# Linear-attention block followed by a routed mixture of gated experts

A Trainium2 kernel in raw Bass, and a series of changes to it. Each change is traced through the code, then its result is given.

The kernel runs in phases: attention with layer normalisation and residual, a softmax router, a search for routing limits, and the expert feed-forward. In the first two phases `run_slots` pipelines 16 token tiles, each of 4 × 128 tokens, so that a slot serves an `ahead`, a `front` and a `back` tile over two buffer sets indexed by `u`. The tensor engine writes products and transposes to PSUM, the scalar engine evacuates many of them and evaluates table functions, the vector engine does statistics and elementwise work, and GpSimd keeps results and forms low-order parts. Each engine has its own instruction stream, and only counted semaphores order one against another. `start_semaphores` starts those in `sems` at `ONE`, so a wait for increments totalling n is written `ONE + n`.

## The inputs

The reference program's inputs, by name, type and shape:

~~~text
L0_attn_x: float32 [16, 512, 128]
L0_attn_Wq: float32 [128, 128]
L0_attn_Wk: float32 [128, 128]
L0_attn_Wv: float32 [128, 128]
L0_attn_Wp: float32 [128, 128]
L0_attn_bp: float32 [128]
L0_attn_conv_w: float32 [128, 3]
L0_attn_conv_b: float32 [128]
L0_ffn_Wr: float32 [128, 64]
L0_ffn_br: float32 [64]
L0_ffn_Wup: float32 [64, 128, 32]
L0_ffn_bup: float32 [64, 32]
L0_ffn_Wgate: float32 [64, 128, 32]
L0_ffn_bgate: float32 [64, 32]
L0_ffn_Wdown: float32 [64, 32, 128]
L0_ffn_bdown: float32 [64, 128]
~~~

## The kernel

This version passes the check below. Parts that the changes do not touch are left out, as marked.

~~~python
from contextlib import ExitStack
import concourse.bass as bass
from concourse import mybir
F32 = mybir.dt.float32
F32R = mybir.dt.float32r
I32 = mybir.dt.int32
ALU = mybir.AluOpType
ACT = mybir.ActivationFunctionType
AX_X = mybir.AxisListType.X
P = 128
BATCH, SEQ = 16, 512
TOK = BATCH * SEQ
TT = SEQ // P
NT = TOK // P
HEADS, HD = 16, 8
E, H = 64, 32
CH = E * H // P
EPC = P // H
GROUP, KEEP = 64, 16
NG = TOK // GROUP
BUDGET = NG * KEEP
HALF = TOK // 2
HB = BATCH // 2
LN_EPS = 1e-5
DEN_EPS = 1e-6
SAMPLE = HALF // 4
LEVELS = (1.0 / E, 1.25 / E)
LEVEL_ROUNDS = 4
SPREAD = 0.025
SLACK = 40.0
ROUNDS = 1
CHUNK = 32
FOUND = HALF // CHUNK * 8
RUN = 256
WG = 2 * RUN // GROUP
ROUND = float(1 << 23)
ABOVE = 1e6
C_ID, C_BLOCK, C_ONES, C_PAIR, C_IOTA, C_TRI, C_HEAD, C_SEL = 0, 128, 256, 384, 512, 640, 704, 720
C_END = C_SEL + CH * P
V_CONV, V_CONVB, V_BUP, V_BGATE = 0, 3, 4, 4 + CH
V_END = 4 + 2 * CH
ONE = 1
def start_semaphores(nc, sems, zeros=()):
    with nc.Block() as block:
        @block.vector
        def _(dve):
            for s in zeros:
                dve.sem_clear(s)
        @block.sync
        def _(sp):
            for s in sems[0::3]:
                sp.sem_clear(s)
                sp.sem_inc(s, ONE)
        @block.scalar
        def _(act):
            for s in sems[1::3]:
                act.sem_clear(s)
                act.sem_inc(s, ONE)
        @block.tensor
        def _(pe):
            for s in sems[2::3]:
                pe.sem_clear(s)
                pe.sem_inc(s, ONE)
def fold_statistics(dve, st, tmp, mean, chain):
    dve.tensor_tensor(tmp[:, 0, :], st[:, :, 1], st[:, :, 4], ALU.add).then_inc(chain, 1)
    dve.tensor_tensor(tmp[:, 1, :], st[:, :, 1], st[:, :, 4], ALU.subtract).then_inc(chain, 1)
    dve.tensor_tensor(tmp[:, 2, :], st[:, :, 2], st[:, :, 5], ALU.add).then_inc(chain, 1)
    dve.wait_ge(chain, ONE + 3)
    dve.tensor_scalar(mean[:, :], tmp[:, 0, :], 0.5, None, ALU.mult).then_inc(chain, 1)
    dve.tensor_tensor(tmp[:, 3, :], tmp[:, 1, :], tmp[:, 1, :], ALU.mult).then_inc(chain, 1)
    dve.wait_ge(chain, ONE + 5)
    dve.scalar_tensor_tensor(tmp[:, 4, :], tmp[:, 3, :], P / 4.0, tmp[:, 2, :], ALU.mult, ALU.add).then_inc(chain, 1)
def run_slots(eng, slot):
    n = BATCH // 2
    slot((0, 0), None, None)
    slot((0, 1), (0, 0), None)
    with eng.Fori(0, n - 1) as i:
        slot((i + 1, 0), (i, 1), (i, 0))
        slot((i + 1, 1), (i + 1, 0), (i, 1))
    slot(None, (n - 1, 1), (n - 1, 0))
    slot(None, None, (n - 1, 1))
def attention_phase(nc, x, wqT, wkvT, wpT, bp, cst, par, xres, st):
    sems = []
    with ExitStack() as ctx:
        def sb(name, shape, dt=F32):
            return ctx.enter_context(nc.sbuf_tensor(name, shape, dt))
        def sb2(name, shape, dt=F32):
            return [sb(f"{name}{u}", shape, dt) for u in range(2)]
        def ps2(name, shape):
            return [ctx.enter_context(nc.psum_tensor(f"{name}{u}", shape, F32)) for u in range(2)]
        def sem(name):
            sems.append(ctx.enter_context(nc.semaphore(name)))
            return sems[-1]
        def sem2(name):
            return [sem(f"{name}{u}") for u in range(2)]
# ... lines 96 to 98 left out
        bp_sb = sb("bp_sb", [1, SEQ])
        rstd = sb("rstd", [P, NT])
        std = sb("std", [P, NT])
        tmp = sb("tmp", [P, 5, NT])
        mean = sb("mean", [P, NT])
        x2s = sb2("x2s", [P, TT, P])
        bst = sb2("bst", [P, TT, 6])
        stat = sb2("stat", [P, 2, TT])
        xn = sb2("xn", [P, TT, P])
        xnT = sb2("xnT", [P, SEQ + 2])
        eq = sb2("eq", [P, SEQ])
        rq = sb2("rq", [P, SEQ])
        ek = sb2("ek", [P, TT, P])
        rk = sb2("rk", [P, TT, P])
        qT = sb2("qT", [P, SEQ])
        kk = sb2("kk", [P, TT, P])
        v1 = sb2("v1", [P, TT, P + 1])
        loc0 = sb2("loc0", [P, SEQ])
        loc1 = sb2("loc1", [P, SEQ])
        loc2 = sb2("loc2", [P, SEQ])
        kvs = sb2("kvs", [P, P + HEADS])
        den = sb2("den", [P, TT, HEADS])
        rden = sb2("rden", [P, TT, HEADS])
        att = sb2("att", [P, TT, P])
        yT = sb2("yT", [P, SEQ])
        psT = ps2("psT", [P, SEQ])
        psQ = ps2("psQ", [P, SEQ])
        psKV = ps2("psKV", [P, TT, 2 * P])
        x_in = [sem(f"x_in{k}") for k in range(4)]
        w_in = sem("w_in")
        bn1_done = sem("bn1_done")
        st2_done = sem2("st2_done")
        var_done = sem("var_done")
        x2_kept = sem2("x2_kept")
        std_done = sem("std_done")
        rstd_done = sem("rstd_done")
        pads_done = sem("pads_done")
        stat_done = sem2("stat_done")
        xn_ready = sem2("xn_ready")
        xT_ps = sem2("xT_ps")
        xnT_ready = sem2("xnT_ready")
        q_ps = sem2("q_ps")
        kv_ps = sem2("kv_ps")
        q_act = sem2("q_act")
        kv_act = sem2("kv_act")
        loc0_ready = sem2("loc0_ready")
        loc1_ready = sem2("loc1_ready")
        loc2_ready = sem2("loc2_ready")
        q_ready = sem2("q_ready")
# ... lines 148 to 156 left out
        o_ps = sem2("o_ps")
        x2_ready = sem2("x2_ready")
        bn2_done = sem2("bn2_done")
        NX = 4
        start_semaphores(nc, sems)
        block = ctx.enter_context(nc.Block())
        @block.sync
        def _(sp):
            xt = x.rearrange("b (j p) d -> p (b j) d", p=P)
            for k in range(NX):
                n = NT // NX
                sp.dma_start(xres[:, k * n:(k + 1) * n, :], xt[:, k * n:(k + 1) * n, :]).then_inc(x_in[k], 16)
        @block.gpsimd
        def _(pool):
            for u in range(2):
                pool.memset(xnT[u][:, 0:1], 0.0).then_inc(pads_done, 1)
                pool.memset(xnT[u][:, SEQ + 1:SEQ + 2], 0.0).then_inc(pads_done, 1)
                pool.memset(v1[u][:, :, P:P + 1], 1.0).then_inc(pads_done, 1)
            with pool.Fori(0, BATCH // 2) as i:
                for u in range(2):
                    pool.wait_ge(x2_ready[u], ONE + i + 1)
                    pool.tensor_copy(xres[:, bass.ds((2 * i + u) * TT, TT), :], x2s[u][:, :, :]).then_inc(x2_kept[u], 1)
        @block.scalar
        def _(act):
            for dst, src in ((wq_sb[:, :], wqT), (wkv_sb[:, :], wkvT), (wp_sb[:, :], wpT), (bp_sb[:, :], bp)):
                act.dma_start(dst, src).then_inc(w_in, 16)
            act.wait_ge(var_done, ONE + 6)
            act.activation(std[:, :], tmp[:, 4, :], ACT.Sqrt, bias=par[:, V_END:V_END + 1],
                           scale=1.0 / P).then_inc(std_done, 1)
            act.wait_ge(pads_done, ONE + 6)
            def slot(ahead, front, back):
                if front:
                    i, u = front
                    act.wait_ge(xT_ps[u], ONE + i + 1)
                    act.wait_ge(loc2_ready[u], ONE + i)
                    act.activation(xnT[u][:, 1:SEQ + 1], psT[u][:, :], ACT.Copy).then_inc(xnT_ready[u], 1)
                    act.wait_ge(q_ps[u], ONE + i + 1)
                    act.wait_ge(q_ready[u], ONE + i)
                    act.activation(eq[u][:, :], psQ[u][:, :], ACT.Exp).then_inc(q_act[u], 1)
                    act.activation(rq[u][:, :], psQ[u][:, :], ACT.Relu).then_inc(q_act[u], 1)
                    act.wait_ge(kv_ps[u], ONE + i + 1)
                    act.wait_ge(k_ready[u], ONE + i)
                    act.activation(ek[u][:, :, :], psKV[u][:, :, 0:P], ACT.Exp).then_inc(kv_act[u], 1)
                    act.activation(rk[u][:, :, :], psKV[u][:, :, 0:P], ACT.Relu).then_inc(kv_act[u], 1)
                    act.wait_ge(kvs_ps[u], ONE + i)
                    act.activation(v1[u][:, :, 0:P], psKV[u][:, :, P:2 * P], ACT.Copy).then_inc(kv_act[u], 1)
                    act.wait_ge(xnT_ready[u], ONE + i + 1)
                    act.wait_ge(loc1_ready[u], ONE + i)
                    act.activation(loc0[u][:, :], xnT[u][:, 1:SEQ + 1], ACT.Identity,
                                   bias=par[:, V_CONVB:V_CONVB + 1],
                                   scale=par[:, V_CONV + 1:V_CONV + 2]).then_inc(loc0_ready[u], 1)
            run_slots(act, slot)
        @block.tensor
        def _(pe):
            pe.wait_ge(w_in, ONE + 64)
            def turn_rows(i, u):
                pe.wait_ge(xn_ready[u], ONE + TT * i + TT)
                pe.wait_ge(y_ready[u], ONE + i)
                for j in range(TT):
                    mm = pe.transpose(psT[u][:, j * P:(j + 1) * P], xn[u][:, j, :], cst[:, C_ID:C_ID + P])
                mm.then_inc(xT_ps[u], 1)
            def query(i, u):
                pe.wait_ge(xnT_ready[u], ONE + i + 1)
# ... lines 220 to 222 left out
            def key_value(i, u):
                pe.wait_ge(at_ready[u], ONE + i)
                for j in range(TT):
                    mm = pe.matmul(psKV[u][:, j, :], xnT[u][:, 1 + j * P:1 + (j + 1) * P], wkv_sb[:, :],
                                   start=True, stop=True)
                mm.then_inc(kv_ps[u], 1)
            def states(i, u):
                pe.wait_ge(k_ready[u], ONE + i + 1)
                pe.wait_ge(kv_act[u], ONE + 3 * i + 3)
                for j in range(TT):
                    mm = pe.matmul(psKV[u][:, 0, 0:P + 1], kk[u][:, j, :], v1[u][:, j, :],
                                   start=(j == 0), stop=(j == TT - 1))
                mm.then_inc(kvs_ps[u], 1)
            def attend(i, u):
                pe.wait_ge(kvs_ready[u], ONE + 2 * i + 2)
                pe.wait_ge(q_ready[u], ONE + i + 1)
                for j in range(TT):
                    mm = pe.matmul(psKV[u][:, j, 0:P + HEADS], qT[u][:, j * P:(j + 1) * P], kvs[u][:, :],
                                   start=True, stop=True)
                mm.then_inc(at_ps[u], 1)
            def turn_attention(i, u):
                pe.wait_ge(at_ready[u], ONE + i + 1)
                for j in range(TT):
                    mm = pe.transpose(psT[u][:, j * P:(j + 1) * P], att[u][:, j, :], cst[:, C_ID:C_ID + P])
                mm.then_inc(aT_ps[u], 1)
            def project(i, u):
                pe.wait_ge(y_ready[u], ONE + i + 1)
                for j in range(TT):
                    mm = pe.matmul(psQ[u][:, j * P:(j + 1) * P], yT[u][:, j * P:(j + 1) * P], wp_sb[:, :],
                                   start=False, stop=(j == TT - 1))
                mm.then_inc(o_ps[u], 1)
            def slot(ahead, front, back):
                if front:
                    turn_rows(*front)
                if back:
                    states(*back)
                    i, u = back
                    pe.wait_ge(q_act[u], ONE + 2 * i + 2)
                    pe.matmul(psQ[u][:, :], cst[0:1, C_ONES:C_ONES + P], bp_sb[:, :], start=True, stop=False)
                if front:
                    query(*front)
                if back:
                    attend(*back)
                if front:
                    key_value(*front)
                if back:
                    turn_attention(*back)
                    project(*back)
            run_slots(pe, slot)
        @block.vector
        def _(dve):
            for k in range(NX):
                dve.wait_ge(x_in[k], ONE + 16)
                for t in range(k * NT // NX, (k + 1) * NT // NX):
                    dve.bn_stats(st[:, t, :], xres[:, t, :]).then_inc(bn1_done, 1)
            dve.wait_ge(bn1_done, ONE + NT)
            fold_statistics(dve, st, tmp, mean, var_done)
            dve.wait_ge(std_done, ONE + 1)
            dve.reciprocal(rstd[:, :], std[:, :]).then_inc(rstd_done, 1)
            dve.wait_ge(rstd_done, ONE + 1)
            def normalise(i, u):
                t0 = (2 * i + u) * TT
                dve.wait_ge(xn_ready[u], ONE + TT * i)
                dve.tensor_scalar(stat[u][:, 0, :], mean[:, bass.ds(t0, TT)], 1.0, None,
                                  ALU.mult).then_inc(stat_done[u], 1)
                dve.tensor_scalar(stat[u][:, 1, :], rstd[:, bass.ds(t0, TT)], 1.0, None,
                                  ALU.mult).then_inc(stat_done[u], 1)
                dve.wait_ge(stat_done[u], ONE + 2 * i + 2)
                dve.wait_ge(xT_ps[u], ONE + i)
                for j in range(TT):
                    dve.tensor_scalar(xn[u][:, j, :], xres[:, bass.ds(t0 + j, 1), :], stat[u][:, 0, j:j + 1],
                                      stat[u][:, 1, j:j + 1], ALU.subtract, ALU.mult).then_inc(xn_ready[u], 1)
            def feature_maps(i, u):
                dve.wait_ge(q_act[u], ONE + 2 * i + 2)
# ... lines 297 to 334 left out
            def add_local(i, u):
                dve.wait_ge(aT_ps[u], ONE + i + 1)
                dve.wait_ge(loc2_ready[u], ONE + i + 1)
                dve.wait_ge(o_ps[u], ONE + i)
                dve.tensor_tensor(yT[u][:, :], psT[u][:, :], loc2[u][:, :], ALU.add).then_inc(y_ready[u], 1)
            def add_residual(i, u):
                dve.wait_ge(o_ps[u], ONE + i + 1)
                dve.wait_ge(x2_kept[u], ONE + i)
                dve.tensor_tensor(x2s[u][:, :, :], psQ[u][:, :].rearrange("p (j d) -> p j d", d=P),
                                  xres[:, bass.ds((2 * i + u) * TT, TT), :], ALU.add).then_inc(x2_ready[u], 1)
            def statistics(i, u):
                dve.wait_ge(x2_ready[u], ONE + i + 1)
                dve.wait_ge(st2_done[u], ONE + i)
                for j in range(TT):
                    dve.bn_stats(bst[u][:, j, :], x2s[u][:, j, :]).then_inc(bn2_done[u], 1)
                dve.wait_ge(bn2_done[u], ONE + TT * i + TT)
                dve.tensor_scalar(st[:, bass.ds((2 * i + u) * TT, TT), :], bst[u][:, :, :], 1.0, None,
                                  ALU.mult).then_inc(st2_done[u], 1)
            def slot(ahead, front, back):
                if back:
                    mask_states(*back)
                    first_tap(*back)
                if ahead:
                    normalise(*ahead)
                if back:
                    divide(*back)
                    last_tap(*back)
                    add_local(*back)
                if front:
                    feature_maps(*front)
                if back:
                    add_residual(*back)
                    statistics(*back)
            run_slots(dve, slot)
def router_phase(nc, wr, br, cst, par, xres, st, xH, xL, score, xsave):
    sems = []
    with ExitStack() as ctx:
        def sb(name, shape, dt=F32):
            return ctx.enter_context(nc.sbuf_tensor(name, shape, dt))
        def sb2(name, shape, dt=F32):
            return [sb(f"{name}{u}", shape, dt) for u in range(2)]
        def ps2(name, shape):
            return [ctx.enter_context(nc.psum_tensor(f"{name}{u}", shape, F32)) for u in range(2)]
        def sem(name):
            sems.append(ctx.enter_context(nc.semaphore(name)))
            return sems[-1]
        def sem2(name):
            return [sem(f"{name}{u}") for u in range(2)]
        wr_sb = sb("wr_sb", [P, E])
        br_sb = sb("br_sb", [P, E])
        tmp = sb("r_tmp", [P, 5, NT])
        mean = sb("r_mean", [P, NT])
        std = sb("r_std", [P, NT])
        rstd = sb("r_rstd", [P, NT])
        stat = sb2("r_stat", [P, 2, TT])
        xn = sb2("r_xn", [P, TT, P])
        xT = sb2("r_xT", [P, SEQ])
        lg = sb2("r_lg", [P, TT, E])
        lc = sb2("r_lc", [P, TT, E])
        mx = sb2("r_mx", [P, TT])
        ex = sb2("r_ex", [P, TT, E])
        sm = sb2("r_sm", [P, TT])
        rs = sb2("r_rs", [P, TT])
        pr = sb2("r_pr", [P, TT, E])
        psT = ps2("r_psT", [P, SEQ])
        psR = ps2("r_psR", [P, TT, E])
        psS = ps2("r_psS", [P, TT // 2, P])
# ... lines 402 to 406 left out
        stat_done = sem2("r_stat_done")
        xn_ready = sem2("r_xn_ready")
        xT_ps = sem2("r_xT_ps")
        xT_ready = sem2("r_xT_ready")
        xH_ready = sem2("r_xH_ready")
        xL_ready = sem2("r_xL_ready")
        lg_ps = sem2("r_lg_ps")
        lg_done = sem2("r_lg_done")
        mx_done = sem2("r_mx_done")
        lc_done = sem2("r_lc_done")
        ex_done = sem2("r_ex_done")
        sm_done = sem2("r_sm_done")
        rs_done = sem2("r_rs_done")
        pr_done = sem2("r_pr_done")
        pT_ps = sem2("r_pT_ps")
        sc_done = sem2("r_sc_done")
        start_semaphores(nc, sems)
        block = ctx.enter_context(nc.Block())
        @block.sync
        def _(sp):
            sp.dma_start(wr_sb[:, :], wr).then_inc(w_in, 16)
            sp.dma_start(br_sb[:, :], br.partition_broadcast(P)).then_inc(w_in, 16)
            sp.dma_start(xsave, xres[:, :, :]).then_inc(saved, 16)
            sp.wait_ge(saved, ONE + 16)
        @block.scalar
        def _(act):
            act.wait_ge(var_done, ONE + 6)
            act.activation(std[:, :], tmp[:, 4, :], ACT.Sqrt, bias=par[:, V_END:V_END + 1],
                           scale=1.0 / P).then_inc(std_done, 1)
            def slot(ahead, front, back):
                if back:
                    i, u = back
                    act.wait_ge(lc_done[u], ONE + i + 1)
                    act.wait_ge(pr_done[u], ONE + i)
                    act.activation(ex[u][:, :, :], lc[u][:, :, :], ACT.Exp).then_inc(ex_done[u], 1)
                if ahead:
                    i, u = ahead
                    act.wait_ge(xT_ps[u], ONE + i + 1)
                    act.wait_ge(lg_ps[u], ONE + i)
                    act.wait_ge(xL_ready[u], ONE + i)
                    act.activation(xT[u][:, :], psT[u][:, :], ACT.Copy).then_inc(xT_ready[u], 1)
                    act.activation(xH[:, bass.ds((i + u * HB) * SEQ, SEQ)], psT[u][:, :],
                                   ACT.Copy).then_inc(xH_ready[u], 1)
                if back:
                    i, u = back
                    act.wait_ge(pT_ps[u], ONE + i + 1)
                    dst = score[u * E:(u + 1) * E, bass.ds(i * SEQ, SEQ)].rearrange("e (a r t) -> e a r t", r=2, t=P)
                    for r in range(2):
                        act.activation(dst[:, :, r, :], psS[u][r * E:(r + 1) * E, :, :],
                                       ACT.Copy).then_inc(sc_done[u], 1)
            run_slots(act, slot)
        @block.gpsimd
        def _(pool):
            with pool.Fori(0, HB) as i:
                for u in range(2):
                    pool.wait_ge(xH_ready[u], ONE + i + 1)
                    at = bass.ds((i + u * HB) * SEQ, SEQ)
                    pool.tensor_tensor(xL[:, at], xT[u][:, :], xH[:, at].bitcast(F32),
                                       ALU.subtract).then_inc(xL_ready[u], 1)
        @block.tensor
        def _(pe):
            pe.wait_ge(w_in, ONE + 32)
            def slot(ahead, front, back):
                if front:
                    i, u = front
                    pe.wait_ge(xT_ready[u], ONE + i + 1)
                    pe.wait_ge(lg_done[u], ONE + i)
                    for j in range(TT):
                        mm = pe.matmul(psR[u][:, j, :], xT[u][:, j * P:(j + 1) * P], wr_sb[:, :],
                                       start=True, stop=True)
                    mm.then_inc(lg_ps[u], 1)
                if ahead:
                    i, u = ahead
                    pe.wait_ge(xn_ready[u], ONE + TT * i + TT)
                    pe.wait_ge(xH_ready[u], ONE + i)
                    for j in range(TT):
                        mm = pe.transpose(psT[u][:, j * P:(j + 1) * P], xn[u][:, j, :], cst[:, C_ID:C_ID + P])
                    mm.then_inc(xT_ps[u], 1)
                if back:
                    i, u = back
                    pe.wait_ge(pr_done[u], ONE + i + 1)
                    pe.wait_ge(sc_done[u], ONE + 2 * i)
                    for j in range(0, TT, 2):
                        mm = pe.transpose(psS[u][:, j // 2, :], pr[u][:, j:j + 2, :].rearrange("p a e -> p (a e)"),
                                          cst[:, C_ID:C_ID + P])
                    mm.then_inc(pT_ps[u], 1)
            run_slots(pe, slot)
        @block.vector
        def _(dve):
            fold_statistics(dve, st, tmp, mean, var_done)
            dve.wait_ge(std_done, ONE + 1)
            dve.reciprocal(rstd[:, :], std[:, :]).then_inc(rstd_done, 1)
            dve.wait_ge(rstd_done, ONE + 1)
            dve.wait_ge(w_in, ONE + 32)
            def normalise(i, u):
                t0 = (i + u * HB) * TT
                dve.wait_ge(xn_ready[u], ONE + TT * i)
                dve.tensor_scalar(stat[u][:, 0, :], mean[:, bass.ds(t0, TT)], 1.0, None,
                                  ALU.mult).then_inc(stat_done[u], 1)
                dve.tensor_scalar(stat[u][:, 1, :], rstd[:, bass.ds(t0, TT)], 1.0, None,
                                  ALU.mult).then_inc(stat_done[u], 1)
                dve.wait_ge(stat_done[u], ONE + 2 * i + 2)
                dve.wait_ge(xT_ps[u], ONE + i)
                for j in range(TT):
                    dve.tensor_scalar(xn[u][:, j, :], xres[:, bass.ds(t0 + j, 1), :], stat[u][:, 0, j:j + 1],
                                      stat[u][:, 1, j:j + 1], ALU.subtract, ALU.mult).then_inc(xn_ready[u], 1)
            def shift(i, u):
                dve.wait_ge(lg_ps[u], ONE + i + 1)
                dve.wait_ge(lc_done[u], ONE + i)
                dve.tensor_tensor(lg[u][:, :, :], psR[u][:, :, :],
                                  br_sb[:, :].unsqueeze(1).broadcast_to([P, TT, E]),
                                  ALU.add).then_inc(lg_done[u], 1)
                dve.wait_ge(lg_done[u], ONE + i + 1)
                dve.tensor_reduce(mx[u][:, :], lg[u][:, :, :], AX_X, ALU.max).then_inc(mx_done[u], 1)
                dve.wait_ge(mx_done[u], ONE + i + 1)
                dve.wait_ge(ex_done[u], ONE + i)
                dve.tensor_tensor(lc[u][:, :, :], lg[u][:, :, :],
                                  mx[u][:, :].unsqueeze(2).broadcast_to([P, TT, E]),
                                  ALU.subtract).then_inc(lc_done[u], 1)
            def scale(i, u):
                dve.wait_ge(ex_done[u], ONE + i + 1)
                dve.wait_ge(rs_done[u], ONE + i)
                dve.tensor_reduce(sm[u][:, :], ex[u][:, :, :], AX_X, ALU.add).then_inc(sm_done[u], 1)
                dve.wait_ge(sm_done[u], ONE + i + 1)
                dve.wait_ge(pr_done[u], ONE + i)
                dve.reciprocal(rs[u][:, :], sm[u][:, :]).then_inc(rs_done[u], 1)
                dve.wait_ge(rs_done[u], ONE + i + 1)
                dve.wait_ge(pT_ps[u], ONE + i)
                dve.tensor_tensor(pr[u][:, :, :], ex[u][:, :, :],
                                  rs[u][:, :].unsqueeze(2).broadcast_to([P, TT, E]),
                                  ALU.mult).then_inc(pr_done[u], 1)
            def slot(ahead, front, back):
                if back:
                    shift(*back)
                if ahead:
                    normalise(*ahead)
                if back:
                    scale(*back)
            run_slots(dve, slot)
# ... lines 546 to 583 left out
    def __init__(self):
        self.total = 0
    def one(self):
        self.total += 1
        return 1
# ... lines 589 to 602 left out
def routing_phase(nc, wupT, wgateT, wdn, bdn, sel, cst, score, wU, wG, wD, selR, bdR, onesR, w_stage, bd_stage):
    sems = []
    with ExitStack() as ctx:
        def sb(name, shape, dt=F32):
            return ctx.enter_context(nc.sbuf_tensor(name, shape, dt))
        def sem(name):
            sems.append(ctx.enter_context(nc.semaphore(name)))
            return sems[-1]
# ... lines 611 to 642 left out
        G = sb("G", [E, NG])
        M = sb("M", [E, NG])
# ... lines 645 to 667 left out
        psC = ctx.enter_context(nc.psum_tensor("psC", [E, 1], F32))
        psA = ctx.enter_context(nc.psum_tensor("psA", [E, NG], F32))
        psB = ctx.enter_context(nc.psum_tensor("psB", [E, NG], F32))
        psS = ctx.enter_context(nc.psum_tensor("psS", [P, LEVEL_ROUNDS], F32))
        psK = ctx.enter_context(nc.psum_tensor("psK", [P, 2], F32))
        psQ = ctx.enter_context(nc.psum_tensor("psQ", [P, 2], F32))
        psX = ctx.enter_context(nc.psum_tensor("psX", [1, 1], F32))
# ... lines 675 to 691 left out
        chain = sem("chain")
        lim_ready = sem("lim_ready")
        lim_moved = sem("lim_moved")
        reach_ready = sem("reach_ready")
# ... lines 696 to 704 left out
        def _(sp):
            sp.dma_start(w_stage[:, :], wupT).then_inc(w_in[0], 16)
            for r in range(0, P, E):
                sp.dma_start(bd_stage[r:r + E, :], bdn).then_inc(w_in[4], 16)
            sp.wait_ge(w_low, ONE + 1)
            sp.dma_start(w_stage[:, :], wgateT).then_inc(w_in[1], 16)
            sp.wait_ge(w_low, ONE + 2)
            sp.dma_start(w_stage[:, :], wdn).then_inc(w_in[2], 16)
            sp.wait_ge(w_low, ONE + 3)
            sp.dma_start(w_stage[:, :], sel).then_inc(w_in[3], 16)
        @block.gpsimd
        def _(pool):
            pool.memset(bdR[E:P, 1, :].bitcast(F32), 0.0).then_inc(bd_zero, 1)
            pool.wait_ge(bd_zero, ONE + 1)
            for n, w in enumerate((wU, wG, wD)):
                pool.wait_ge(w_high, ONE + n + 1)
                pool.tensor_tensor(w[:, 1, :], w_stage[:, :], w[:, 0, :].bitcast(F32),
                                   ALU.subtract).then_inc(w_low, 1)
            pool.wait_ge(w_high, ONE + 4)
            pool.wait_ge(w_low, ONE + 3)
            pool.tensor_tensor(bdR[0:E, 1, :], bd_stage[0:E, :], bdR[0:E, 0, :].bitcast(F32),
                               ALU.subtract).then_inc(w_low, 1)
        @block.scalar
        def _(act):
            for n, w in enumerate((wU, wG, wD)):
                act.wait_ge(w_in[n], ONE + 16)
                act.activation(w[:, 0, :], w_stage[:, :], ACT.Copy).then_inc(w_high, 1)
            act.wait_ge(w_in[4], ONE + 32)
            act.activation(bdR[:, 0, :], bd_stage[:, :], ACT.Copy).then_inc(w_high, 1)
            act.wait_ge(w_in[3], ONE + 16)
            act.activation(selR[:, :], w_stage[:, :], ACT.Copy).then_inc(w_high, 1)
            act.activation(onesR[:, :], cst[:, C_ONES:C_ONES + 2], ACT.Copy).then_inc(w_high, 1)
            act.wait_ge(lim_ready, ONE + 2)
            act.activation(lim2[0:E, :], lim[:, :], ACT.Copy).then_inc(lim_moved, 1)
            act.activation(lim2[E:P, :], lim[:, :], ACT.Copy).then_inc(lim_moved, 1)
        @block.tensor
        def _(pe):
            ones = cst[0:E, C_ONES:C_ONES + E]
            for n in range(LEVEL_ROUNDS):
                pe.wait_ge(level_counted, ONE + n + 1)
                pe.matmul(psS[:, n:n + 1], cst[:, C_ONES:C_ONES + P], lcnt[:, n:n + 1],
                          start=True, stop=True).then_inc(level_ps, 1)
            for n in range(1 + ROUNDS):
                pe.wait_ge(limits_counted, ONE + 2 * n + 2)
                pe.matmul(psK[:, :], cst[:, C_PAIR:C_PAIR + P], hcnt[n][:, :],
                          start=True, stop=True).then_inc(limits_ps, 1)
                if n == 0:
                    pe.wait_ge(groups_ready, ONE + 1)
                    pe.matmul(psQ[:, :], cst[0:E, C_ONES:C_ONES + P], whole[0:E, 1:3],
                              start=True, stop=True).then_inc(groups_ps, 1)
            for n in range(6):
                pe.wait_ge(missed_ready, ONE + n + 1)
                mm = pe.matmul(psS[0:1, 0:1], cst[:, C_ONES:C_ONES + 1], missed[:, n:n + 1], start=n == 0, stop=n == 5)
            mm.then_inc(missed_ps, 1)
            for b in range(31):
                pe.wait_ge(cnt_ready, ONE + b + 1)
                pe.matmul(psC[:, :], ones, cnt[:, :], start=True, stop=True).then_inc(cnt_ps, 1)
            pe.wait_ge(tie_in, ONE + 2)
            pe.matmul(psC[:, :], ones, cnt[:, :], start=True, stop=True).then_inc(tie_ps, 1)
            pe.matmul(psA[:, :], ones, eqg[:, :], start=True, stop=True).then_inc(tie_ps, 1)
            pe.matmul(psB[:, :], cst[0:E, C_TRI:C_TRI + E], eqg[:, :], start=True, stop=True).then_inc(tie_ps, 1)
            pe.wait_ge(reach_ready, ONE + 2)
            pe.matmul(psX[:, :], cst[:, C_ONES:C_ONES + 1], reach[:, 0:1], start=True, stop=False)
            pe.matmul(psX[:, :], cst[:, C_ONES:C_ONES + 1], reach[:, 1:2], start=False, stop=True).then_inc(reach_ps, 1)
        @block.vector
        def _(dve):
# ... lines 771 to 986 left out
            dve.tensor_tensor(mins[:, :], big[:, :], M[:, :], ALU.add).then_inc(chain, 1)
            dve.tensor_scalar(lim[:, 1:2], cnt[:, :], float(GROUP), None, ALU.mult).then_inc(lim_ready, 1)
            dve.wait_ge(chain, ONE + 10)
            dve.tensor_reduce(lim[:, 0:1], mins[:, :], AX_X, ALU.min).then_inc(lim_ready, 1)
            dve.wait_ge(lim_moved, ONE + 2)
            thr = lim2[:, 0:1]
# ... lines 993 to 1023 left out
def experts_phase(nc, out, xsave, par, cst, score, xH, xL, wU, wG, wD, selR, bdR, onesR):
    sems = []
    with ExitStack() as ctx:
        def sb(name, shape, dt=F32, side="left"):
            return ctx.enter_context(nc.sbuf_tensor(name, shape, dt, side=side))
        def sb2(name, shape, dt=F32):
            return [sb(f"{name}{u}", shape, dt) for u in range(2)]
        def ps2(name, shape):
            return [ctx.enter_context(nc.psum_tensor(f"{name}{u}", shape, F32)) for u in range(2)]
        def sem(name):
            sems.append(ctx.enter_context(nc.semaphore(name)))
            return sems[-1]
        def sem2(name):
            return [sem(f"{name}{u}") for u in range(2)]
# ... lines 1038 to 1051 left out
        psO = ctx.enter_context(nc.psum_tensor("psO", [P, SEQ], F32))
        psT = ctx.enter_context(nc.psum_tensor("psT_e", [P, SEQ], F32))
        fs_high = sem2("fs_high")
        fs_ready = sem2("fs_ready")
        raw_in = [ctx.enter_context(nc.semaphore(f"raw_in{u}")) for u in range(2)]
        xr_in = [ctx.enter_context(nc.semaphore(f"xr_in{u}")) for u in range(2)]
# ... lines 1058 to 1074 left out
        QC = 2 * CH // 4
        LAG = 4
        TURN = LAG + 1
        SUMS = TURN + 3
# ... lines 1079 to 1081 left out
        def _(sp):
            with sp.Fori(0, HB) as i:
                for h in range(2):
                    sp.wait_ge(y_ready[h], ONE + TT * i + TT)
                    sp.dma_start(out_t[bass.ds(i + h * HB, 1)].rearrange("b p j d -> (b p) j d"),
                                 xr[h][:, :, :]).then_inc(y_out[h], 16)
            for h in range(2):
                sp.wait_ge(y_out[h], ONE + 16 * HB)
        @block.gpsimd
        def _(pool):
            with pool.Fori(0, HB) as i:
                for h in range(2):
                    pool.wait_ge(y_out[h], ONE + 16 * i)
                    for part in (0, E):
                        pool.dma_start(raw[h][part:part + E, :],
                                       score[h * E:(h + 1) * E, bass.ds(i * SEQ, SEQ)]).then_inc(raw_in[h], 16)
                    pool.dma_start(xr[h][:, :, :], xsave[:, bass.ds((i + h * HB) * TT, TT), :]).then_inc(xr_in[h], 16)
                    pool.wait_ge(raw_in[h], 32 * i + 32)
                    pool.tensor_tensor(fs[h][:, :], raw[h][:, :], cst[:, C_ONES:C_ONES + 1].broadcast_to([P, SEQ]),
                                       ALU.mult).then_inc(fs_high[h], 1)
                    pool.wait_ge(fs_high[h], ONE + i + 1)
                    pool.tensor_tensor(fs[h][E:P, :], raw[h][E:P, :], fs[h][E:P, :].bitcast(F32),
                                       ALU.subtract).then_inc(fs_ready[h], 1)
                    pool.wait_ge(fs_ready[h], ONE + i + 1)
# ... lines 1106 to 1111 left out
        def back(i, g, k, first=False):
            if g >= k:
                return i, g - k
            return None if first else (i - 1, 2 * CH + g - k)
# ... lines 1116 to 1120 left out
        def _(act):
            def silu(i, g):
                p, n, c = g % 2, i * CH + g // 2, g % CH
                act.wait_ge(up_ps[p], ONE + n + 1)
                act.wait_ge(gated_ready[p], ONE + n)
                act.activation(act_u[p][:, :], psU[p][:, :], ACT.Silu,
                               bias=par[:, V_BUP + c:V_BUP + c + 1]).then_inc(silu_ready[p], 1)
            def high_part(i, g):
                p, n, q, m = g % 2, i * CH + g // 2, g % 4, i * QC + g // 4
                act.wait_ge(hid_ready[p], ONE + n + 1)
                act.wait_ge(down_done[q], ONE + m)
                act.activation(hidH[q][:, :], hid[p][:, :], ACT.Copy).then_inc(hidH_ready[q], 1)
            def store_sum(i, h):
                act.wait_ge(down_done[3], ONE + i * QC + (h + 1) * QC // 2)
                act.wait_ge(oTT_ps[h], ONE + i)
                act.activation(oT[h][:, :], psO[:, :], ACT.Copy).then_inc(oT_ready[h], 1)
            def step(i, g, first):
                h, c = g // CH, g % CH
                before = batch_before(i, h, first)
                if c == LAG and before:
                    store_sum(*before)
                silu(i, g)
                if back(i, g, 2, first):
                    high_part(*back(i, g, 2))
            run_pairs(act, step)
            for g in range(2 * CH - 2, 2 * CH):
                high_part(HB - 1, g)
            store_sum(HB - 1, 1)
        @block.tensor
        def _(pe):
            def products(i, g):
                h, c = g // CH, g % CH
                p, n = g % 2, i * CH + g // 2
                tok = bass.ds((i + h * HB) * SEQ, SEQ)
                lo, hi = c * P, (c + 1) * P
                if c == 0:
                    pe.wait_ge(fs_ready[h], ONE + i + 1)
                for w, ps, used, done in ((wU, psU, silu_ready, up_ps), (wG, psG, gated_ready, gate_ps)):
                    pe.wait_ge(used[p], ONE + n)
                    pe.matmul(ps[p][:, :], w[:, 0, lo:hi], xL[:, tok], start=True, stop=False)
                    pe.matmul(ps[p][:, :], w[:, 0, lo:hi], xH[:, tok], start=False, stop=False)
                    pe.matmul(ps[p][:, :], w[:, 1, lo:hi], xH[:, tok], start=False, stop=True).then_inc(done[p], 1)
                pe.wait_ge(hid_ready[p], ONE + n)
                pe.matmul(psF[p][:, :], selR[:, lo:hi], fs[h][:, :], start=True, stop=True).then_inc(score_ps[p], 1)
            def down(i, g):
                q, m, c = g % 4, i * QC + g // 4, g % CH
                pe.wait_ge(hidH_ready[q], ONE + m + 1)
                pe.wait_ge(hidL_ready[q], ONE + m + 1)
                pe.matmul(psO[:, :], wD[:, 1, c * P:(c + 1) * P], hidH[q][:, :], start=False, stop=False)
                pe.matmul(psO[:, :], wD[:, 0, c * P:(c + 1) * P], hidH[q][:, :], start=False, stop=False)
                pe.matmul(psO[:, :], wD[:, 0, c * P:(c + 1) * P], hidL[q][:, :], start=False,
                          stop=(c == CH - 1)).then_inc(down_done[q], 1)
            def begin(i, h):
                pe.wait_ge(oT_ready[1 - h], ONE + i + h)
                pe.matmul(psO[:, :], bdR[:, 0, :], fs[h][:, :], start=True, stop=False)
                pe.matmul(psO[:, :], bdR[:, 1, :], fs[h][:, :], start=False, stop=False)
            def score_sums(i, h):
                pe.wait_ge(y_ready[1 - h], ONE + TT * (i + h))
                for j in range(TT):
                    mm = pe.matmul(psT[:, 2 * j:2 * j + 2], fs[h][:, j * P:(j + 1) * P], onesR[:, :],
                                   start=True, stop=True)
                mm.then_inc(den_ps[h], 1)
            def turn(i, h):
                pe.wait_ge(oT_ready[h], ONE + i + 1)
                pe.wait_ge(den_done[h], ONE + i + 1)
                for j in range(TT):
                    mm = pe.transpose(psT[:, j * P:(j + 1) * P], oT[h][:, j * P:(j + 1) * P], cst[:, C_ID:C_ID + P])
                mm.then_inc(oTT_ps[h], 1)
            def step(i, g, first):
                h, c = g // CH, g % CH
                before = batch_before(i, h, first)
                products(i, g)
                if c == LAG:
                    begin(i, h)
                if back(i, g, LAG, first):
                    down(*back(i, g, LAG))
                if c == TURN and before:
                    turn(*before)
                if c == SUMS:
                    score_sums(i, h)
            run_pairs(pe, step)
            for g in range(2 * CH - LAG, 2 * CH):
                down(HB - 1, g)
            turn(HB - 1, 1)
# ... lines 1205 to 1260 left out
def build(nc, a, out):
    with ExitStack() as ctx:
        def sb(name, shape, dt=F32):
            return ctx.enter_context(nc.sbuf_tensor(name, shape, dt))
# ... lines 1265 to 1268 left out
        xsave = nc.dram_tensor("xsave", [P, NT, P], F32).ap()
        tables_in = ctx.enter_context(nc.semaphore("tables_in"))
        eps_set = ctx.enter_context(nc.semaphore("eps_set"))
        with nc.Block() as block:
            @block.sync
            def _(sp):
                sp.dma_start(cst[:, :], a["cst"][:, 0:C_SEL]).then_inc(tables_in, 16)
                sp.dma_start(par[:, 0:V_END], a["par"]).then_inc(tables_in, 16)
                sp.wait_ge(tables_in, 32)
            @block.gpsimd
            def _(pool):
                pool.memset(par[:, V_END:V_END + 1], LN_EPS).then_inc(eps_set, 1)
                pool.wait_ge(eps_set, 1)
        with nc.sbuf_tensor("xres", [P, NT, P], F32, side="right") as xres:
# ... lines 1283 to 1292 left out
        with (nc.sbuf_tensor("w_stage", [P, E * H], F32) as w_stage,
              nc.sbuf_tensor("bd_stage", [P, P], F32) as bd_stage):
# ... lines 1295 to 1311 left out
def kernel(**inputs):
# ... lines 1313 to 1319 left out
    arrays = {
# ... lines 1321 to 1324 left out
        "bp": np.tile(attn("bp"), TT).reshape(1, SEQ),
# ... lines 1326 to 1337 left out
    aps = {k: nc.dram_tensor(k + "_dram", x.shape, F32, kind="ExternalInput").ap() for k, x in arrays.items()}
    out = nc.dram_tensor("out_dram", (BATCH, SEQ, P), F32, kind="ExternalOutput").ap()
# ... lines 1340 to 1343 left out
~~~

## The check

Each version is built for the chip and then run in the instruction-level simulator with its race detector on. The run must end, and the outputs must be finite and agree with the reference within bounds. A version can fail by a data race (a PSUM bank conflict among them), a semaphore race, a deadlock, NaN or inf, wrong values, a read of memory that it has not written, or a refusal by the build. The simulator fills memory that was never written with NaN and refuses most reads of bytes that still belong to an earlier tile.

## Change 1, to the kernel above

~~~diff
--- before.py
+++ after.py
@@ -273,8 +273,11 @@
         def _(dve):
             for k in range(NX):
                 dve.wait_ge(x_in[k], ONE + 16)
-                for t in range(k * NT // NX, (k + 1) * NT // NX):
-                    dve.bn_stats(st[:, t, :], xres[:, t, :]).then_inc(bn1_done, 1)
+                with dve.Fori(k * NT // NX // TT, (k + 1) * NT // NX // TT) as i:
+                    for j in range(TT):
+                        t = bass.ds(i * TT + j, 1)
+                        dve.bn_stats(st[:, t, :].rearrange("p o s -> p (o s)"),
+                                     xres[:, t, :].rearrange("p o d -> p (o d)")).then_inc(bn1_done, 1)
             dve.wait_ge(bn1_done, ONE + NT)
             fold_statistics(dve, st, tmp, mean, var_done)
             dve.wait_ge(std_done, ONE + 1)
@@ -434,13 +437,8 @@
             act.activation(std[:, :], tmp[:, 4, :], ACT.Sqrt, bias=par[:, V_END:V_END + 1],
                            scale=1.0 / P).then_inc(std_done, 1)
             def slot(ahead, front, back):
-                if back:
-                    i, u = back
-                    act.wait_ge(lc_done[u], ONE + i + 1)
-                    act.wait_ge(pr_done[u], ONE + i)
-                    act.activation(ex[u][:, :, :], lc[u][:, :, :], ACT.Exp).then_inc(ex_done[u], 1)
-                if ahead:
-                    i, u = ahead
+                if front:
+                    i, u = front
                     act.wait_ge(xT_ps[u], ONE + i + 1)
                     act.wait_ge(lg_ps[u], ONE + i)
                     act.wait_ge(xL_ready[u], ONE + i)
@@ -449,6 +447,9 @@
                                    ACT.Copy).then_inc(xH_ready[u], 1)
                 if back:
                     i, u = back
+                    act.wait_ge(lc_done[u], ONE + i + 1)
+                    act.wait_ge(pr_done[u], ONE + i)
+                    act.activation(ex[u][:, :, :], lc[u][:, :, :], ACT.Exp).then_inc(ex_done[u], 1)
                     act.wait_ge(pT_ps[u], ONE + i + 1)
                     dst = score[u * E:(u + 1) * E, bass.ds(i * SEQ, SEQ)].rearrange("e (a r t) -> e a r t", r=2, t=P)
                     for r in range(2):
@@ -469,19 +470,17 @@
             def slot(ahead, front, back):
                 if front:
                     i, u = front
+                    pe.wait_ge(xn_ready[u], ONE + TT * i + TT)
+                    pe.wait_ge(xH_ready[u], ONE + i)
+                    for j in range(TT):
+                        mm = pe.transpose(psT[u][:, j * P:(j + 1) * P], xn[u][:, j, :], cst[:, C_ID:C_ID + P])
+                    mm.then_inc(xT_ps[u], 1)
                     pe.wait_ge(xT_ready[u], ONE + i + 1)
                     pe.wait_ge(lg_done[u], ONE + i)
                     for j in range(TT):
                         mm = pe.matmul(psR[u][:, j, :], xT[u][:, j * P:(j + 1) * P], wr_sb[:, :],
                                        start=True, stop=True)
                     mm.then_inc(lg_ps[u], 1)
-                if ahead:
-                    i, u = ahead
-                    pe.wait_ge(xn_ready[u], ONE + TT * i + TT)
-                    pe.wait_ge(xH_ready[u], ONE + i)
-                    for j in range(TT):
-                        mm = pe.transpose(psT[u][:, j * P:(j + 1) * P], xn[u][:, j, :], cst[:, C_ID:C_ID + P])
-                    mm.then_inc(xT_ps[u], 1)
                 if back:
                     i, u = back
                     pe.wait_ge(pr_done[u], ONE + i + 1)
~~~

The change rolls the first-pass `bn_stats` into a `Fori` with run-time tile indices, and moves the router's row transposes and the copies into `xT` and `xH` from the `ahead` tile to the `front` tile. Two things are to be checked: whether every wait in the reordered router slots can be met by work issued earlier, and whether the indices cover each tile of `st` and `xres` once.

Count the tiles (0,0), (0,1), (1,0) and so on as t = 0 to 15; slot t holds `ahead` t, `front` t−1, `back` t−2. The vector engine normalises t in slot t, and the tensor engine transposes it in slot t+1, where `xH_ready[u]` at `ONE + i` asks only for tile t−2. In slot t+1 the scalar engine handles `front` t first, giving `xT_ready`; `lg_done` of t−2 came from `shift` in slot t, so the logits follow. For `back` t−1 the chain is `lc_done`, `ex_done`, `pr_done`, `pT_ps`, and its `shift` needs logits from slot t. Every wait points backwards. `psT[u]` is rewritten after `xT_ready` and `xH_ready`, `xT[u]` after `lg_ps` and `xL_ready`, `ex[u]` after `pr_done`.

`NT` is 64, `NX` and `TT` are 4, so the `Fori` for k runs i from 4k to 4k+3, and `i * TT + j` covers 16k to 16k+15. That is the range `x_in[k]` delivers. The 64 increments meet `ONE + NT`, and the rearranged operands are [128, 6] and [128, 128].

Verdict: it passes the check.

Result: the version passed the check.

## Change 2, on top of change 1

~~~diff
--- before.py
+++ after.py
@@ -481,6 +481,13 @@
                         mm = pe.matmul(psR[u][:, j, :], xT[u][:, j * P:(j + 1) * P], wr_sb[:, :],
                                        start=True, stop=True)
                     mm.then_inc(lg_ps[u], 1)
+                if ahead:
+                    i, u = ahead
+                    pe.wait_ge(xn_ready[u], ONE + TT * i + TT)
+                    pe.wait_ge(xH_ready[u], ONE + i)
+                    for j in range(TT):
+                        mm = pe.transpose(psT[u][:, j * P:(j + 1) * P], xn[u][:, j, :], cst[:, C_ID:C_ID + P])
+                    mm.then_inc(xT_ps[u], 1)
                 if back:
                     i, u = back
                     pe.wait_ge(pr_done[u], ONE + i + 1)
~~~

The change adds transposes of the `ahead` tile into `psT` to the router's tensor-engine slot, beside those already done for the `front` tile. Two things are to be checked: whether `xT_ps[u]` reaches each awaited count only when that tile's transposes are done, and whether `psT[u]` stays unwritten while the scalar engine copies it to `xT` and `xH`.

In slot 0 the tensor engine has `ahead` = (0,0): four transposes into `psT[0]`, and `xT_ps[0]` goes from 1 to 2. In slot 1 `front` is (0,0), so the same four transposes are issued again and the count goes to 3. The scalar engine's slot 1 awaits `xT_ps[u], ONE + i + 1`, which is 2 for this tile. The first set alone meets it, with the second set still to come. The count 3, awaited for (1,0), is also reached before any transpose of (1,0); that fault lies later, since (0,0) comes first.

`psT[0]` is [128, 512] fp32, one 2 KiB bank per partition. The second set's guard, `pe.wait_ge(xH_ready[u], ONE + i)`, asks for 1, the starting value, and `xn_ready[0]` already stands at 5. The scalar engine's `lg_ps` and `xL_ready` waits also ask for 1. So the copy into `xT[0]` reads `psT[0]` while the tensor engine rewrites it, with no wait between them. The values are equal, but the Trainium skill's PSUM page makes two engines in one bank and quadrant a hardware collision.

Verdict: it fails with a data race.

Result: the version failed with a data race.

~~~text
PsumBankConflict: PSUM bank conflict (core 0): Activation READ(r_psT0) and the earlier PE WRITE(r_psT0) both use PSUM bank 0, partitions 0-31, and nothing orders them: the earlier instruction is PE instruction #424 and engine Activation is only synchronized with PE instructions through #420. Two engines may not access one 2048-byte PSUM bank within the same 32-partition quadrant at the same time, reads included and whether or not their bytes overlap (here partitions 0-127 on PE and 0-127 on Activation): the bank is one single-ported RAM per partition and the hardware does not arbitrate. On trn2 the NEFF runs to completion and NRT reports TRAINIUM_NC_ERROR_TYPE_PSUM_COLLISION (NRT_EXEC_COMPLETED_WITH_ERR, code 1004), a colliding read can return corrupted data and a colliding Activation or DVE write is mostly dropped; measured for every pairing of a PE write, an Activation read or write and a DVE read or write in one block, clean across quadrants and across banks. Order the two with a semaphore wait, or put them on different banks. (neuron-cc's scheduler fences such pairs, in a pass concourse does not run; Tile serializes the accesses to each PSUM bank.)
[cut]
~~~

## Change 3, on top of change 1

~~~diff
--- before.py
+++ after.py
@@ -437,8 +437,13 @@
             act.activation(std[:, :], tmp[:, 4, :], ACT.Sqrt, bias=par[:, V_END:V_END + 1],
                            scale=1.0 / P).then_inc(std_done, 1)
             def slot(ahead, front, back):
-                if front:
-                    i, u = front
+                if back:
+                    i, u = back
+                    act.wait_ge(lc_done[u], ONE + i + 1)
+                    act.wait_ge(pr_done[u], ONE + i)
+                    act.activation(ex[u][:, :, :], lc[u][:, :, :], ACT.Exp).then_inc(ex_done[u], 1)
+                if ahead:
+                    i, u = ahead
                     act.wait_ge(xT_ps[u], ONE + i + 1)
                     act.wait_ge(lg_ps[u], ONE + i)
                     act.wait_ge(xL_ready[u], ONE + i)
~~~

The change makes the router's scalar-engine slot run an `Exp` for the `back` tile first and take `xT` and `xH` from the `ahead` tile, leaving the later `back` block as it is. Two things are to be checked: whether each `xT_ps` wait can be met with the transposes issued for `front`, and whether `ex[u]` and `ex_done[u]` stay in step with `scale`.

Counting tiles from 0 in slot order, the scalar engine's slot t now awaits `xT_ps` for `ahead` tile t, which the tensor engine transposes as `front` in its slot t+1. To get there it must leave slot t, whose waits include `xT_ready` of t−1, `lg_done` of t−3, `pr_done` of t−2 and `sc_done` of t−4. Only `pr_done` hangs on the scalar engine's slot t, through `scale` and `ex_done`, and the `Exp` at the head comes before the `xT_ps` wait. These waits can be met.

A slot with a `back` tile now holds two `Exp` instructions, each with `.then_inc(ex_done[u], 1)`. Tile (0,0) therefore takes `ex_done[0]` from 1 to 3. For (1,0), `scale` awaits `ONE + i + 1`, which is 3, so that tile's own `Exp` is not needed. The vector engine goes from `shift` of (1,0) through `normalise` of (2,0) into the `tensor_reduce` reading `ex[0]`. The head `Exp` of (1,0) awaits only `lc_done[0]` at 3, from that `shift`, and `pr_done[0]` at 2, from (0,0). Its write to `ex[0]` and the read are unordered.

Verdict: it fails with a data race.

Result: the version failed with a data race.

~~~text
RaceCondition: Single-core race (core 0)
WRITE(r_ex0) without proper synchronization with prior op READ(r_ex0) which is DVE instruction #476, but this WRITE is only synchronized with DVE instructions through #469.
Prior Instruction I-1622 : DVE TensorReduce wait:S[r_rs_done0]>=R[DVE_tmp_1560] out=[dt.float32@r_sm0_set:[[4, 128], [1, 4]]] in=[dt.float32@r_ex0_set:[[256, 128], [64, 4], [1, 64]]] op=AluOpType.add axis=AxisListType.X  update:S[r_sm_done0]++1
Current Instruction I-1309 : ACT Activation wait:S[r_pr_done0]>=R[Activation_tmp_1306] out=[dt.float32@r_ex0_set:[[256, 128], [1, 256]]] in=[dt.float32@r_lc0_set:[[256, 128], [1, 256]], 0, 1, 0] func=ActivationFunctionType.Exp  update:S[r_ex_done0]++1
~~~

## Change 4, to the kernel above

~~~diff
--- before.py
+++ after.py
@@ -734,7 +734,7 @@
             act.wait_ge(w_in[3], ONE + 16)
             act.activation(selR[:, :], w_stage[:, :], ACT.Copy).then_inc(w_high, 1)
             act.activation(onesR[:, :], cst[:, C_ONES:C_ONES + 2], ACT.Copy).then_inc(w_high, 1)
-            act.wait_ge(lim_ready, ONE + 2)
+            act.wait_ge(lim_ready, ONE + 1)
             act.activation(lim2[0:E, :], lim[:, :], ACT.Copy).then_inc(lim_moved, 1)
             act.activation(lim2[E:P, :], lim[:, :], ACT.Copy).then_inc(lim_moved, 1)
         @block.tensor
~~~

The change lowers the count of `lim_ready` that the scalar engine awaits before copying `lim` into both halves of `lim2`, from `ONE + 2` to `ONE + 1`. Two things are to be checked: whether both columns of `lim` are complete before either copy reads them, and whether the `lim_moved` wait ensures that `thr` reads final values from `lim2`.

`lim` is filled in two steps on the vector engine. `dve.tensor_scalar(lim[:, 1:2], cnt[:, :], float(GROUP), None, ALU.mult)` writes column 1 and raises `lim_ready` from 1 to 2. Then come `dve.wait_ge(chain, ONE + 10)` and the `tensor_reduce` of `mins` into `lim[:, 0:1]`, which raises it to 3. The scalar engine now waits for `ONE + 1`, which is 2, and `act.activation(lim2[0:E, :], lim[:, :], ACT.Copy)` reads both columns. Its release comes with column 1, and no line holds it for the reduction, which must pass over `mins` before column 0 has a value. The first copy thus reads column 0 unwritten. The `with` of `xres` has closed before that of `w_stage` opens, so what lies there may be a remnant of `xres` or bytes never written, but is no limit.

`lim_moved` rises once per copy, and `dve.wait_ge(lim_moved, ONE + 2)` does place `thr = lim2[:, 0:1]` after both. That count certifies that copies were made, not that their source was complete. The refused read of `lim` comes before `thr` is used; on a chip a false limit would pass into it.

Verdict: it reads memory that it has not written, or goes out of bounds.

Result: the version read memory that it had not written, or went out of bounds.

~~~text
RuntimeError: Attempt to read data for sbuf tensor lim (id: 153) accessed memory that's potentially conflicting with
  - xres (line 1282, 
~~~

## Change 5, on top of change 1

~~~diff
--- before.py
+++ after.py
@@ -126,7 +126,9 @@
         psKV = ps2("psKV", [P, TT, 2 * P])
         x_in = [sem(f"x_in{k}") for k in range(4)]
         w_in = sem("w_in")
-        bn1_done = sem("bn1_done")
+        staged = sem2("staged")
+        bn1_done = sem2("bn1_done")
+        st1_done = sem2("st1_done")
         st2_done = sem2("st2_done")
         var_done = sem("var_done")
         x2_kept = sem2("x2_kept")
@@ -172,6 +174,12 @@
                 pool.memset(xnT[u][:, 0:1], 0.0).then_inc(pads_done, 1)
                 pool.memset(xnT[u][:, SEQ + 1:SEQ + 2], 0.0).then_inc(pads_done, 1)
                 pool.memset(v1[u][:, :, P:P + 1], 1.0).then_inc(pads_done, 1)
+            for k in range(NX):
+                pool.wait_ge(x_in[k], ONE + 16)
+                with pool.Fori(k * BATCH // NX // 2, (k + 1) * BATCH // NX // 2) as i:
+                    for u in range(2):
+                        pool.wait_ge(bn1_done[u], ONE + TT * i)
+                        pool.tensor_copy(x2s[u][:, :, :], xres[:, bass.ds((2 * i + u) * TT, TT), :]).then_inc(staged[u], 1)
             with pool.Fori(0, BATCH // 2) as i:
                 for u in range(2):
                     pool.wait_ge(x2_ready[u], ONE + i + 1)
@@ -271,14 +279,18 @@
             run_slots(pe, slot)
         @block.vector
         def _(dve):
-            for k in range(NX):
-                dve.wait_ge(x_in[k], ONE + 16)
-                with dve.Fori(k * NT // NX // TT, (k + 1) * NT // NX // TT) as i:
+            with dve.Fori(0, BATCH // 2) as i:
+                for u in range(2):
+                    dve.wait_ge(staged[u], ONE + i + 1)
+                    dve.wait_ge(st1_done[u], ONE + i)
                     for j in range(TT):
-                        t = bass.ds(i * TT + j, 1)
-                        dve.bn_stats(st[:, t, :].rearrange("p o s -> p (o s)"),
-                                     xres[:, t, :].rearrange("p o d -> p (o d)")).then_inc(bn1_done, 1)
-            dve.wait_ge(bn1_done, ONE + NT)
+                        dve.bn_stats(bst[u][:, j, :], x2s[u][:, j, :]).then_inc(bn1_done[u], 1)
+                for u in range(2):
+                    dve.wait_ge(bn1_done[u], ONE + TT * i + TT)
+                    dve.tensor_scalar(st[:, bass.ds((2 * i + u) * TT, TT), :], bst[u][:, :, :], 1.0, None,
+                                      ALU.mult).then_inc(st1_done[u], 1)
+            for u in range(2):
+                dve.wait_ge(st1_done[u], ONE + BATCH // 2)
             fold_statistics(dve, st, tmp, mean, var_done)
             dve.wait_ge(std_done, ONE + 1)
             dve.reciprocal(rstd[:, :], std[:, :]).then_inc(rstd_done, 1)
~~~

The change has GpSimd stage `xres` into `x2s` for the first-pass `bn_stats`, whose results go through `bst` into `st` under new semaphores. Two things are to be checked: whether `staged` and `bn1_done` keep each `x2s[u]` from being refilled before its statistics are read, and whether `st1_done` orders the copies from `bst` before its reuse and before `fold_statistics`.

For each k GpSimd runs i over 2k and 2k+1, and `(2 * i + u) * TT` then covers tiles 16k to 16k+15, the quarter that its `x_in[k]` wait has delivered. Before refilling `x2s[u]` it waits for `bn1_done[u]` at `ONE + TT * i`, which is all four `bn_stats` of each of the i earlier fills. The vector engine reads fill i only after `staged[u]` reaches `ONE + i + 1`. At i = 0 GpSimd's wait asks for the starting value, and afterwards each side needs only the other's previous step, so neither blocks. The vector engine's later reads of `xres` follow `x_in` through `staged`.

`bst[u]` is written after `st1_done[u]` reaches `ONE + i`, meaning i copies into `st` are complete. Each copy first waits for `bn1_done[u]` at `ONE + TT * i + TT`, so its four rows are there. Eight trips with two copies of four tiles fill all 64 entries of `st`. Both `st1_done[u]` waits for `ONE + BATCH // 2`, which is 9, stand before `fold_statistics`, and the main loop's reuse of `bst` and `x2s` comes after them.

Verdict: it passes the check.

Result: the version passed the check.

## Change 6, on top of change 5

~~~diff
--- before.py
+++ after.py
@@ -449,8 +449,13 @@
             act.activation(std[:, :], tmp[:, 4, :], ACT.Sqrt, bias=par[:, V_END:V_END + 1],
                            scale=1.0 / P).then_inc(std_done, 1)
             def slot(ahead, front, back):
-                if front:
-                    i, u = front
+                if back:
+                    i, u = back
+                    act.wait_ge(lc_done[u], ONE + i + 1)
+                    act.wait_ge(pr_done[u], ONE + i)
+                    act.activation(ex[u][:, :, :], lc[u][:, :, :], ACT.Exp).then_inc(ex_done[u], 1)
+                if ahead:
+                    i, u = ahead
                     act.wait_ge(xT_ps[u], ONE + i + 1)
                     act.wait_ge(lg_ps[u], ONE + i)
                     act.wait_ge(xL_ready[u], ONE + i)
~~~

The change places an `Exp` of the `back` tile at the head of the router's scalar-engine slot and switches its `xT` and `xH` copies from `front` to `ahead`. Two things are to be checked: whether `ex_done[u]` advances once per tile with `ex[u]` unwritten while `scale` reads it, and whether the tensor engine can reach the transposes that each `xT_ps[u]` wait needs.

The slot now contains two `Exp` instructions under `if back:`, and each ends in `.then_inc(ex_done[u], 1)`. After tile (0,0) `ex_done[0]` is 3: the starting 1 plus two. `scale` for tile (1,0) opens with `dve.wait_ge(ex_done[u], ONE + i + 1)`, which asks for 3 and so no longer depends on any `Exp` of (1,0). The vector engine finishes `shift` of (1,0), runs `normalise` of (2,0) and starts `dve.tensor_reduce(sm[u][:, :], ex[u][:, :, :], AX_X, ALU.add)` on `ex[0]`. The head `Exp` of (1,0) is released by `lc_done[0]` at 3, the end of that same `shift`, and by `pr_done[0]` at 2, left by (0,0). Nothing orders its write of `ex[0]` against the reduction, which can sum the exponentials of (0,0). This is a data race.

The transposes that `xT_ps` counts for `ahead` tile t belong to the tensor engine's next slot, where t is `front`. Leaving slot t needs `pr_done` of t−2, hence `ex_done` of t−2, which the head `Exp` raises before the scalar engine waits on `xT_ps`. The transposes are reachable, so the doubled count decides.

Verdict: it fails with a data race.

Result: the version failed with a data race.

~~~text
RaceCondition: Single-core race (core 0)
WRITE(r_ex0) without proper synchronization with prior op READ(r_ex0) which is DVE instruction #492, but this WRITE is only synchronized with DVE instructions through #485.
Prior Instruction I-1556 : DVE TensorReduce wait:S[r_rs_done0]>=R[DVE_tmp_1494] out=[dt.float32@r_sm0_set:[[4, 128], [1, 4]]] in=[dt.float32@r_ex0_set:[[256, 128], [64, 4], [1, 64]]] op=AluOpType.add axis=AxisListType.X  update:S[r_sm_done0]++1
Current Instruction I-1243 : ACT Activation wait:S[r_pr_done0]>=R[Activation_tmp_1240] out=[dt.float32@r_ex0_set:[[256, 128], [1, 256]]] in=[dt.float32@r_lc0_set:[[256, 128], [1, 256]], 0, 1, 0] func=ActivationFunctionType.Exp  update:S[r_ex_done0]++1
~~~
